# A change to a kernel

A Trainium2 kernel in raw Bass. Each change is traced through the code before it is run; then its result is given, and at the end why.

## The inputs

From the reference program:

~~~python
kernel_name = 'mk_prb_d1_jaxref_r4_f7dfc9'
_drawn_inputs = setup_inputs
def setup_inputs(seed: int=0):
    np.random.seed(seed)
    _w = jnp.asarray
    def _L0_attn_setup():
        import jax, jax.numpy as jnp
        import numpy as np
        B, S, D, H = (2, 512, 512, 16)
        HD = D // H
        def _alibi_slopes(num_heads):
            ratio = 2.0 ** (-8.0 / num_heads)
            return ratio ** jnp.arange(1, num_heads + 1, dtype=jnp.float32)
        key = jax.random.key(seed)
        ks = jax.random.split(key, 9)
        sd = 1.0 / np.sqrt(D)
        inp = {'x': jax.random.normal(ks[0], (B, S, D), dtype=jnp.float32)}
        for i, name in enumerate(['Wq', 'Wk', 'Wv', 'Wo']):
            inp[name] = jax.random.normal(ks[1 + i], (D, D), dtype=jnp.float32) * sd
        for i, name in enumerate(['bq', 'bk', 'bv', 'bo']):
            inp[name] = jax.random.normal(ks[5 + i], (D,), dtype=jnp.float32) * 0.02
        return inp
    _L0_attn_in = _L0_attn_setup()
    def _L0_ffn_setup():
        import jax, jax.numpy as jnp
        import numpy as np
        E = 8
        TOP_K = 2
        D = 512
        F_E = 2048 // E
        EPS = 1e-06
        SCALE = E / TOP_K
        key = jax.random.key(seed)
        ks = jax.random.split(key, 6)
        B, S = (2, 512)
        std = 0.02
        return {'hidden_states': jax.random.normal(ks[0], (B, S, D), jnp.float32), 'router_w': jax.random.normal(ks[1], (E, D), jnp.float32) * std, 'norm_w': jnp.ones((D,), jnp.float32), 'gate_w': jax.random.normal(ks[2], (E, D, F_E), jnp.float32) * std, 'up_w': jax.random.normal(ks[3], (E, D, F_E), jnp.float32) * std, 'down_w': jax.random.normal(ks[4], (E, F_E, D), jnp.float32) * std}
    _L0_ffn_in = _L0_ffn_setup()
    _d = {'L0_attn_x': _L0_attn_in['x'], 'L0_attn_Wq': _L0_attn_in['Wq'], 'L0_attn_bq': _L0_attn_in['bq'], 'L0_attn_Wk': _L0_attn_in['Wk'], 'L0_attn_bk': _L0_attn_in['bk'], 'L0_attn_Wv': _L0_attn_in['Wv'], 'L0_attn_bv': _L0_attn_in['bv'], 'L0_attn_Wo': _L0_attn_in['Wo'], 'L0_attn_bo': _L0_attn_in['bo'], 'L0_ffn_router_w': _L0_ffn_in['router_w'], 'L0_ffn_norm_w': _L0_ffn_in['norm_w'], 'L0_ffn_gate_w': _L0_ffn_in['gate_w'], 'L0_ffn_up_w': _L0_ffn_in['up_w'], 'L0_ffn_down_w': _L0_ffn_in['down_w']}
    _x0 = _d['L0_attn_x']
    _d['L0_attn_x'] = jax.random.normal(jax.random.fold_in(jax.random.key(seed), 1), (2, 2048, 512), dtype=_x0.dtype)
    del _x0
    return _d
def setup_inputs(seed=0):
    import zlib
    import numpy as np
    out = dict(_drawn_inputs(seed))
    spreads = {'L0_ffn_norm_w': (1.0, 0.2)}
    factors = {'L0_attn_bq': 8.0, 'L0_attn_bk': 8.0, 'L0_attn_bv': 3.213, 'L0_attn_bo': 3.144}
    for name, (base, spread) in spreads.items():
        noise = np.random.default_rng([zlib.crc32(name.encode()), seed]).standard_normal(out[name].shape)
        drawn = base * np.exp(spread * noise) if base else spread * noise
        out[name] = jnp.asarray(drawn.astype(out[name].dtype))
    for name, factor in factors.items():
        out[name] = (out[name] * factor).astype(out[name].dtype)
    return out
~~~

## The kernel

This version passes the check below. Parts that the changes do not touch are left out, as marked.

~~~python
from contextlib import ExitStack
import concourse.bass as bass
from concourse import mybir
F32 = mybir.dt.float32
F32R = mybir.dt.float32r
BF16 = mybir.dt.bfloat16
I32 = mybir.dt.int32
U32 = mybir.dt.uint32
ACT = mybir.ActivationFunctionType
ALU = mybir.AluOpType
AX = mybir.AxisListType
P = 128
B, S, D, H = 2, 2048, 512, 16
HD = D // H
E, TOP_K = 8, 2
F = 2048 // E
T = B * S
TT = T // P
QT = S // P
KD = D // P
KF = F // P
CH = 512
TPC = CH // P
NCH = T // CH
G = D // P
HPG = P // HD
NH = B * H
NMT = (TOP_K * T + E * (P - 1)) // P
LN_EPS, RMS_EPS = 1e-5, 1e-6
MOE_SCALE = E / TOP_K
SCALE = float(HD) ** -0.5
NEG = -float(2 ** 100)
ROW_BIAS, ROW_MAX, ROWS = 96, 98, 100
S_UNITS = [(qc, kt) for qc in range(S // CH) for kt in range(TPC * (qc + 1))]
NS = len(S_UNITS)
M_WIDE = 512
M_PARTS = S // M_WIDE
M_UNITS = [(qt, part) for qt in range(QT) for part in range((qt * P) // M_WIDE + 1)]
NM = len(M_UNITS)
M_SLOTS = NM + 1
def s_span(u):
    qc, kt = S_UNITS[u]
    q0 = max(CH * qc, P * kt)
    return q0, CH * (qc + 1) - q0
def m_span(m):
    qt, part = M_UNITS[m]
    k0 = part * M_WIDE
    return k0, min((qt + 1) * P, k0 + M_WIDE) - k0
LAST_UNIT = [max(u for u in range(NS) if S_UNITS[u][0] == qc) for qc in range(S // CH)]
FULL_WHOLE = [u for u, (qc, kt) in enumerate(S_UNITS) if kt < TPC * qc and kt % TPC == TPC - 1][::2]
SPLIT = [s_span(u)[1] > 2 * P and u not in FULL_WHOLE for u in range(NS)]
NSPLIT = sum(SPLIT)
PV_LAG = 6
LOW_LAG = 2
M_END = 0.8
def attend_order():
    total, m_total = sum(s_span(u)[1] for u in range(NS)), sum(m_span(m)[1] for m in range(NM))
    order, m, done, m_done, w_at = [], 0, 0, 0, None
    for u in range(NS):
        order.append(("S", u, 0))
        done += s_span(u)[1]
        if SPLIT[(u - LOW_LAG) % NS]:
            order.append(("L", (u - LOW_LAG) % NS, int(u < LOW_LAG)))
        while m < NM and m_done <= done / (M_END * total) * m_total:
            order.append(("M", m, 0))
            m_done += m_span(m)[1]
            m += 1
            if m == NM:
                order.append(("X", 0, 0))
                w_at = u + 2
        if u == w_at:
            order.append(("W", 0, 0))
        order.append(("V", (u - PV_LAG) % NS, int(u < PV_LAG)))
        if (u - PV_LAG - 1) % NS in LAST_UNIT:
            order.append(("O", LAST_UNIT.index((u - PV_LAG - 1) % NS), int(u < PV_LAG + 1)))
    return order
ATTEND = attend_order()
HEADS_RING = 3
P_RING = 8
M_BUFS, S_BUFS = 4, 2
LOOPS = (NH - 2) // HEADS_RING
assert LOOPS * HEADS_RING == NH - 2
def low_count(h, u):
    return NSPLIT * h + sum(SPLIT[:u + 1])
VS = 3 * HD
STEPS_PER_PAIR = 34
class Links:
    def __init__(self, eng, sem):
        self.eng, self.sem, self.base, self.n = eng, sem, 0, 0
    def __call__(self, ins):
        self.n += 1
        ins.then_inc(self.sem, 1)
        self.eng.wait_ge(self.sem, self.base + self.n)
def attention_and_experts(nc, x, Wq, bq, Wk, bk, Wv, bv, Wo, bo, rwT, nw, gate_w, up_w, down_w,
                          cst, rows, alibi, spread, token_pairs, no_pairs, no_rows, out):
    with ExitStack() as top:
        def dram(name, shape, dt):
            return nc.dram_tensor(name, shape, dt).ap()
        q_hi_d, q_lo_d = dram("q_hi_d", [B, D, S], F32), dram("q_lo_d", [B, D, S], F32)
        k_hi_d, k_lo_d = dram("k_hi_d", [B, D, S], F32), dram("k_lo_d", [B, D, S], F32)
        ctx_d = dram("ctx_d", [B * D, S], F32)
        weight_sums_d = dram("weight_sums_d", [NH, S], F32)
        inverse_d = dram("inverse_d", [2, NH, S], F32)
        bias_d = dram("bias_d", [H, 2, S], F32)
        xn_d = dram("xn_d", [T + P, D], F32)
        list_d = dram("list_d", [NMT * P, 2], I32)
        v_d = dram("v_d", [B, H, P, QT * VS], F32)
        def sb(ctx, name, shape, dt):
            return ctx.enter_context(nc.sbuf_tensor(name, shape, dt))
        def ps(ctx, name, shape, dt=F32):
            return ctx.enter_context(nc.psum_tensor(name, shape, dt))
        def sem(ctx, name):
            return ctx.enter_context(nc.semaphore(name))
        consts = sb(top, "consts", [P, 5, P], F32)
        ident, triu, ones = consts[:, 0, :], consts[:, 3, :], consts[:, 4, :]
        mask_r = sb(top, "mask_r", [P, 3, P], BF16)
        ident_r, mask_m, mask_s = mask_r[:, 0, :], mask_r[:, 1, :], mask_r[:, 2, :]
        rows_c = sb(top, "rows_c", [P, E + NMT + 1], F32)
        top_val = sb(top, "top_val", [P, TT, 8], F32)
        top_idx = sb(top, "top_idx", [P, TT, 8], U32)
        slot = sb(top, "slot", [P, TT, TOP_K], U32)
        tile_expert = sb(top, "tile_expert", [1, NMT + 1], I32)
        project(nc, sb, ps, sem, locals())
        attend(nc, sb, ps, sem, locals())
        with ExitStack() as late:
            lists = sb(late, "lists", [P, NMT, 2], I32)
            w_hi = sb(late, "gu_hi", [P, E, KD, 2 * F], F32R)
            w_lo = sb(late, "gu_lo", [P, E, KD, 2 * F], F32R)
            output(nc, sb, ps, sem, locals())
            experts(nc, sb, ps, sem, locals())
def project(nc, sb, ps, sem, t):
    x = t["x"]
    consts, mask_r, ident = t["consts"], t["mask_r"], t["ident"]
    top_val, top_idx = t["top_val"], t["top_idx"]
    NJ = 2 * G + TPC
    BANKS = 4
    QK_RING = 4
    with ExitStack() as ctx:
        w_raw = sb(ctx, "w_raw", [P, KD, D], F32)
        w_hi = sb(ctx, "w_hi", [P, 3, KD, D], F32R)
        w_lo = sb(ctx, "w_lo", [P, 3, KD, D], F32R)
        rw_raw = sb(ctx, "rw_raw", [P, KD, E], F32)
        nw_col = sb(ctx, "nw_col", [P, KD], F32)
        rw = sb(ctx, "rw", [P, KD, 2 * E], F32R)
        b_col = sb(ctx, "b_col", [P, 2, G], F32)
        bv_row = sb(ctx, "bv_row", [P, D], F32)
        al_raw = sb(ctx, "al_raw", [H, CH], F32)
        al = sb(ctx, "al", [H, 2, CH], F32R)
        xs = sb(ctx, "xs", [P, 2, TPC, D], F32)
        x_hi = sb(ctx, "x_hi", [P, 2, KD, CH], F32R)
        x_lo = sb(ctx, "x_lo", [P, 2, KD, CH], F32R)
        qk_hi = sb(ctx, "qk_hi", [P, QK_RING, CH], F32R)
        qk_lo = sb(ctx, "qk_lo", [P, QK_RING, CH], F32R)
        v_raw = sb(ctx, "v_raw", [P, TPC, D], F32)
        v_rows = sb(ctx, "v_rows", [P, 2, H, TPC, VS], F32R)
        squares = sb(ctx, "squares", [P, D], F32)
# ... lines 157 to 205 left out
        N_SMALL = 10
        block = ctx.enter_context(nc.Block())
        def x_rows(c):
            return x[bass.ds(c * CH, CH), :].rearrange("(j p) d -> p j d", p=P)
        @block.sync
        def _(sp):
            sp.dma_start(xs[:, 0], x_rows(0)).then_inc(x_loaded[0], 16)
            for dst, src in ((consts[:, :, :], t["cst"].rearrange("p (a n) -> p a n", a=5)),
# ... lines 214 to 222 left out
                sp.dma_start(dst, src).then_inc(small_loaded, 16)
            for w, name in enumerate(("Wq", "Wk", "Wv")):
                if w:
                    sp.wait_ge(w_split, w)
# ... lines 227 to 256 left out
            with nc.sync.Fori(0, NCH // 2 - 1) as i:
                chunk(2 * i, 0, True)
                chunk(2 * i + 1, 1, True)
            chunk(NCH - 2, 0, False)
            chunk(NCH - 1, 1, False)
            sp.wait_ge(small_loaded, 16 * N_SMALL)
            sp.wait_ge(al_stored, 16 * (S // CH))
# ... lines 264 to 280 left out
            def v_low(c, par, j):
                pool.wait_ge(v_high_ready, TPC * c + j + 1)
                nc.gpsimd.tensor_tensor(v_rows[:, par, :, j, 2 * HD:VS], v_raw[:, j].rearrange("p (h w) -> p h w", h=H),
                                        v_rows[:, par, :, j, 0:HD].bitcast(F32), ALU.subtract).then_inc(v_low_ready, 1)
# ... lines 285 to 290 left out
        def _(act):
            def w_high(w):
                act.wait_ge(w_raw_loaded, 16 * (w + 1))
                nc.scalar.activation(w_hi[:, w], w_raw[:, :, :], ACT.Copy).then_inc(w_hi_done, 1)
            def deviation(c):
                act.wait_ge(ve_ready, c + 1)
                nc.scalar.activation(sd[:, :], ve[:, :], ACT.Sqrt).then_inc(sd_ready, 1)
            def square_sums(c, par):
                for j in range(TPC):
                    act.wait_ge(xn_ready, TPC * c + j + 1)
                    act.wait_ge(ssq_ready, TPC * c + j + 1)
                    nc.scalar.activation(squares[:, :], xs[:, par, j], ACT.Square,
                                         accum_out=ssq[:, j:j + 1]).then_inc(ssq_ready, 1)
            def router_root(c):
                act.wait_ge(ms_ready, c + 1)
                nc.scalar.activation(rsd[:, :], ms[:, :], ACT.Sqrt).then_inc(rsd_ready, 1)
            def x_high(c, par, k):
                act.wait_ge(xt_ready, KD * c + k + 1)
                nc.scalar.activation(x_hi[:, par, k], xt[:, k % 2], ACT.Copy).then_inc(xh_ready, 1)
            def qk_high(c, g):
                act.wait_ge(pj_ready, NJ * c + g + 1)
                act.wait_ge(qk_stored[g % QK_RING], 32 * (2 * G // QK_RING * c + g // QK_RING + 1))
                nc.scalar.activation(qk_hi[:, g % QK_RING], pj[:, g % BANKS], ACT.Identity,
                                     bias=b_col[:, g // G, g % G:g % G + 1]).then_inc(qk_hi_ready, 1)
            def v_high(c, par, j):
                act.wait_ge(pj_used, BANKS + NJ * c + 2 * G + j + 1)
                if j == 0:
                    act.wait_ge(v_stored[par], 16 * (c // 2 + 1))
                nc.scalar.activation(v_rows[:, par, :, j, 0:HD], v_raw[:, j].rearrange("p (h w) -> p h w", h=H),
                                     ACT.Copy).then_inc(v_high_ready, 1)
# ... lines 321 to 350 left out
            chunk(NCH - 2, 0, True)
            chunk(NCH - 1, 1, False)
        @block.vector
        def _(dve):
            step = Links(dve, dve_step)
            def inverse_root(out, var, root):
                step(nc.vector.reciprocal(out, root))
                step(nc.vector.tensor_tensor(newton[:, :], out, out, ALU.mult))
                step(nc.vector.tensor_tensor(newton[:, :], newton[:, :], var, ALU.mult))
                step(nc.vector.tensor_scalar(newton[:, :], newton[:, :], -0.5, 1.5, ALU.mult, ALU.add))
                step(nc.vector.tensor_tensor(out, out, newton[:, :], ALU.mult))
            def norm_stats(c, par):
                dve.wait_ge(x_loaded[par], 16 * (c // 2 + 1))
                for j in range(TPC):
                    last = nc.vector.bn_stats(stats[:, j], xs[:, par, j])
                step(last)
                nc.vector.memset(pad[:, :], 0.0)
                for j in range(TPC):
                    last = nc.vector.bn_aggr(mv[:, j], stats[:, j])
                step(last)
                nc.vector.tensor_scalar(ve[:, :], mv[:, :, 1], LN_EPS, None, ALU.add).then_inc(ve_ready, 1)
            def normalise(c, par):
                dve.wait_ge(sd_ready, c + 1)
                inverse_root(rstd[:, :], ve[:, :], sd[:, :])
                for j in range(TPC):
                    nc.vector.tensor_scalar(xs[:, par, j], xs[:, par, j], mv[:, j, 0:1], rstd[:, j:j + 1],
                                            ALU.subtract, ALU.mult).then_inc(xn_ready, 1)
            def mean_square(c):
                dve.wait_ge(ssq_ready, 1 + TPC * (c + 1))
                nc.vector.tensor_scalar(ms[:, :], ssq[:, :], 1.0 / D, RMS_EPS, ALU.mult, ALU.add).then_inc(ms_ready, 1)
            def router_scale(c, par):
                dve.wait_ge(rsd_ready, c + 1)
                inverse_root(rms[:, par], ms[:, :], rsd[:, :])
            def w_low(w):
                dve.wait_ge(w_hi_done, w + 1)
                nc.vector.tensor_tensor(w_lo[:, w], w_raw[:, :, :], w_hi[:, w].bitcast(F32),
                                        ALU.subtract).then_inc(w_split, 1)
            def x_low(c, par, k):
                dve.wait_ge(xh_ready, KD * c + k + 1)
                nc.vector.tensor_tensor(x_lo[:, par, k], xt[:, k % 2], x_hi[:, par, k].bitcast(F32),
                                        ALU.subtract).then_inc(xl_ready, 1)
            def qk_low(c, g):
                dve.wait_ge(qk_hi_ready, 2 * G * c + g + 1)
                nc.vector.scalar_tensor_tensor(qk_lo[:, g % QK_RING], pj[:, g % BANKS], b_col[:, g // G, g % G:g % G + 1],
                                               qk_hi[:, g % QK_RING].bitcast(F32), ALU.add,
                                               ALU.subtract).then_inc(pj_used, 1)
            def keep_values(c, j):
                dve.wait_ge(pj_ready, NJ * c + 2 * G + j + 1)
                dve.wait_ge(v_low_ready, TPC * c + j + 1)
                nc.vector.tensor_tensor(v_raw[:, j], pj[:, j % BANKS], bv_row[:, :], ALU.add).then_inc(pj_used, 1)
# ... lines 401 to 460 left out
            chunk(NCH - 2, 0, True)
            chunk(NCH - 1, 1, False)
        @block.tensor
        def _(pe):
            def transpose_x(c, par, k):
                pe.wait_ge(xn_ready, TPC * (c + 1))
                pe.wait_ge(xl_ready, KD * c + k + 1)
                for j in range(TPC):
                    last = nc.tensor.transpose(xt[:, k % 2, j * P:(j + 1) * P], xs[:, par, j, k * P:(k + 1) * P], ident)
                last.then_inc(xt_ready, 1)
            def tile(c, g, pairs):
                pe.wait_ge(pj_used, NJ * c + g + 1)
                for k in range(KD):
                    for n, (lhsT, rhs) in enumerate(pairs(k)):
                        last = nc.tensor.matmul(pj[:, g % BANKS], lhsT, rhs, start=(k == 0 and n == 0),
                                                stop=(k == KD - 1 and n == 2))
                last.then_inc(pj_ready, 1)
            def qk_tile(c, par, g):
                w, cols = g // G, slice((g % G) * P, (g % G + 1) * P)
                tile(c, g, lambda k: ((w_hi[:, w, k, cols], x_hi[:, par, k]), (w_hi[:, w, k, cols], x_lo[:, par, k]),
                                      (w_lo[:, w, k, cols], x_hi[:, par, k])))
            def v_tile(c, par, j):
                rows = slice(j * P, (j + 1) * P)
                tile(c, 2 * G + j, lambda k: ((x_hi[:, par, k, rows], w_hi[:, 2, k]), (x_hi[:, par, k, rows], w_lo[:, 2, k]),
                                              (x_lo[:, par, k, rows], w_hi[:, 2, k])))
            def router_tiles(c, par):
                pe.wait_ge(r_used, c + 1)
                for j in range(TPC):
                    rows = slice(j * P, (j + 1) * P)
                    for k in range(KD):
                        for n, part in enumerate((x_hi, x_lo)):
                            last = nc.tensor.matmul(pr[:, 2 * E * j:2 * E * (j + 1)], part[:, par, k, rows], rw[:, k],
                                                    start=(k == 0 and n == 0), stop=(k == KD - 1 and n == 1))
                last.then_inc(r_ready, 1)
# ... lines 495 to 514 left out
            chunk(NCH - 2, 0, True)
            chunk(NCH - 1, 1, False)
def attend(nc, sb, ps, sem, t):
    ident, ident_r, mask_m, mask_s = t["ident"], t["ident_r"], t["mask_m"], t["mask_s"]
    with ExitStack() as ctx:
# ... lines 520 to 550 left out
        o_ps = ps(ctx, "o_ps", [P, 2, CH])
# ... lines 552 to 575 left out
        ST_DMAS = 8
        QCS = S // CH
        block = ctx.enter_context(nc.Block())
        def low_operands(u):
            w = s_span(u)[1]
            return (probs_lo[:, u % P_RING, 0:w], probs[:, u % P_RING, 0:w], probs_hi[:, u % P_RING, 0:w].bitcast(F32))
        def transposed(d, n):
            return d[bass.ds(n // H, 1), bass.ds((n % H) * HD, HD), :].rearrange("a r n -> (a r) n")
        @block.sync
        def _(sp):
            sp.dma_start(pairs[:, :, :, :].rearrange("p a k c -> p (a k c)"), t["token_pairs"]).then_inc(ids_loaded, 16)
            def load(n, r, first=False):
                k_hi, k_lo = transposed(t["k_hi_d"], n), transposed(t["k_lo_d"], n)
                q_hi, q_lo = transposed(t["q_hi_d"], n), transposed(t["q_lo_d"], n)
# ... lines 590 to 599 left out
            def place_maxima(n, r):
                sp.wait_ge(m_rows_ready, n + 1)
                for part in range(2):
                    dst = q_st[ROW_MAX + part:ROW_MAX + part + 1, r, :].bitcast(F32).rearrange("o (a b) -> o a b", a=QT)
                    sp.dma_start(dst, m_rows[:, part, :].bitcast(F32)).then_inc(m_placed, 16)
            def store_context(n, qc):
                sp.wait_ge(o_added, 2 + QCS * n + qc + 1)
                at = slice(qc * CH, (qc + 1) * CH)
                sp.dma_start(t["ctx_d"][bass.ds(n * HD, HD), at], high_sums[0:HD, qc % 2, :]).then_inc(ctx_stored[qc % 2], 16)
                sp.dma_start(t["weight_sums_d"][bass.ds(n, 1), at], high_sums[HD:HD + 1, qc % 2, :]).then_inc(ctx_stored[qc % 2], 16)
            load(0, 0, first=True)
            load(1, 1, first=True)
# ... lines 612 to 615 left out
            def step_n(n, r, load_ahead=True, maxima=True, before=True):
                if load_ahead:
                    if before:
                        sp.wait_ge(pv_done, P_RING + NS * n)
                    load((n + 2) % NH, (r + 2) % HEADS_RING)
                for kind, u, back in ATTEND:
                    if kind == "O" and (before or not back):
                        store_context(n - back, u)
                    if maxima and kind == "W":
                        place_maxima(n + 1, (r + 1) % HEADS_RING)
            step_n(0, 0, before=False)
            with nc.sync.Fori(0, LOOPS) as i:
                for k in range(1, HEADS_RING + 1):
                    step_n(HEADS_RING * i + k, k % HEADS_RING)
            step_n(NH - 1, (NH - 1) % HEADS_RING, load_ahead=False, maxima=False)
            store_context(NH - 1, QCS - 1)
            for p in range(2):
# ... lines 633 to 638 left out
        def _(pool):
# ... lines 640 to 645 left out
            def low_part(n, u):
                pool.wait_ge(p_ready, S_BUFS + NS * n + u + 1)
                nc.gpsimd.tensor_tensor(*low_operands(u), ALU.subtract).then_inc(lo_ready, 1)
            def list_tokens(tiles):
                for a in tiles:
                    for k in range(TOP_K):
                        nc.gpsimd.indirect_dma_start(
                            out=t["list_d"], out_offset=bass.IndirectOffsetOnAxis(ap=t["slot"][:, a, k:k + 1], axis=0),
                            in_=pairs[:, a, k, :], in_offset=None).then_inc(listed, 16)
            def step_n(n, tiles=(), before=True):
                for kind, u, back in ATTEND:
                    if back and not before:
                        continue
                    if kind == "L":
                        low_part(n - back, u)
                    if kind == "O" and tiles:
                        list_tokens(tiles[:5])
                        tiles = tiles[5:]
            pool.wait_ge(slots_ready, 1)
            first = TT // 2 + 3
            list_tokens(range(0, 5))
            step_n(0, tiles=range(5, first), before=False)
            with nc.gpsimd.Fori(0, LOOPS) as i:
                for k in range(1, HEADS_RING + 1):
# ... lines 670 to 676 left out
        def _(act):
# ... lines 678 to 683 left out
            def weights(n, u):
                w = s_span(u)[1]
                act.wait_ge(s_ready, NS * n + u + 1)
                act.wait_ge(pv_done, NS * n + u + 1)
                scores = s_ps[:, u % S_BUFS, CH - w:CH]
                if SPLIT[u]:
                    nc.scalar.activation(probs_hi[:, u % P_RING, 0:w], scores, ACT.Exp, scale=SCALE)
                nc.scalar.activation(probs[:, u % P_RING, 0:w], scores, ACT.Exp, scale=SCALE).then_inc(p_ready, 1)
            def take_sums(n, qc):
                act.wait_ge(pv_done, P_RING + NS * n + LAST_UNIT[qc] + 1)
                act.wait_ge(ctx_stored[qc % 2], 32 * (QCS // 2 * n + qc // 2 + 1))
                nc.scalar.activation(high_sums[:, qc % 2, :], o_ps[0:2 * HD, qc % 2, :], ACT.Copy).then_inc(o_copied, 1)
            def step_n(n, before=True):
                for kind, u, back in ATTEND:
                    if kind == "S":
                        weights(n, u)
                    if kind == "O" and (before or not back):
                        take_sums(n - back, u)
            step_n(0, before=False)
            with nc.scalar.Fori(1, NH) as n:
                step_n(n)
            take_sums(NH - 1, QCS - 1)
        @block.vector
        def _(dve):
            step = Links(dve, dve_step)
            V = nc.vector
            def take_maximum(n, m):
                qt, part = M_UNITS[m]
                w = m_span(m)[1]
                dve.wait_ge(m_scored, M_SLOTS * n + m + 1)
                V.tensor_reduce(m_part[:, part, qt:qt + 1], m_ps[:, m % M_BUFS, 0:w], AX.X, ALU.max).then_inc(m_taken, 1)
            def fold_maxima(n):
                dve.wait_ge(m_taken, M_SLOTS * n + NM)
                V.tensor_reduce(m_max[:, :], m_part[:, :, :].rearrange("p a q -> p q a"), AX.X, ALU.max).then_inc(m_taken, 1)
            def maxima_rows(n, placed_before):
                dve.wait_ge(m_scored, M_SLOTS * n + NM + 1)
                if placed_before:
                    dve.wait_ge(m_placed, 32 * n)
                src = m_ps[0:QT, NM % M_BUFS, 0:P]
                step(V.tensor_copy(m_rows[:, 0], src))
                V.tensor_tensor(m_rows[:, 1], src, m_rows[:, 0].bitcast(F32), ALU.subtract).then_inc(m_rows_ready, 1)
            def add_sums(n, qc):
                dve.wait_ge(o_copied, QCS * n + qc + 1)
                high = high_sums[0:HD, qc % 2, :]
                V.tensor_tensor(high, o_ps[2 * HD:VS, qc % 2, :], high, ALU.add).then_inc(o_added, 1)
            def place_tokens():
                numbers, firsts = t["rows_c"][:, 0:E], t["rows_c"][0:1, E:]
# ... lines 731 to 751 left out
                step(last)
                step(V.tensor_scalar(padded_i[:, :], so_far[:, TT - 1, :], float(P - 1), None, ALU.add))
                shift = P.bit_length() - 1
                step(V.tensor_scalar(padded_i[:, :], padded_i[:, :], shift, shift, ALU.logical_shift_right,
                                     ALU.logical_shift_left))
                step(V.tensor_copy(padded[:, :], padded_i[:, :]))
                step(V.tensor_tensor_scan(ends[:, :], t["ones"][:, 0:E], padded[:, :], 0.0, ALU.mult, ALU.add))
                step(V.tensor_tensor(starts[:, :], ends[:, :], padded[:, :], ALU.subtract))
                step(V.tensor_tensor(base[:, :, :], so_far[:, :, :], counts[:, 1], ALU.subtract))
                step(V.tensor_tensor(base[:, :, :], base[:, :, :], counts[:, 0], ALU.add))
                step(V.tensor_tensor(base[:, :, :], base[:, :, :], starts[:, :].unsqueeze(1).to_broadcast([P, TT, E]), ALU.add))
                for k in range(TOP_K):
                    last = V.tensor_tensor(hot[:, k], hot[:, k], base[:, :, :], ALU.mult)
                step(last)
                for k in range(TOP_K):
                    last = V.tensor_reduce(slot_f[:, :, k], hot[:, k], AX.X, ALU.add)
                step(last)
                step(V.tensor_copy(slot_tile_i[:, :, :], slot_f[:, :, :]))
                step(V.tensor_scalar(slot_tile_i[:, :, :], slot_tile_i[:, :, :], shift, None, ALU.logical_shift_right))
                step(V.tensor_copy(slot_tile[:, :, :], slot_tile_i[:, :, :]))
                step(V.tensor_scalar(slot_f[:, :, :], slot_f[:, :, :], float(NMT), None, ALU.mult))
                step(V.tensor_scalar(slot_tile[:, :, :], slot_tile[:, :, :], float(P * NMT - 1), None, ALU.mult))
                V.tensor_tensor(t["slot"][:, :, :], slot_f[:, :, :], slot_tile[:, :, :], ALU.subtract).then_inc(slots_ready, 1)
                step(V.tensor_tensor(passed[:, :, :], firsts.unsqueeze(2).to_broadcast([1, NMT + 1, E]),
                                     ends[0:1, :].unsqueeze(1).to_broadcast([1, NMT + 1, E]), ALU.is_ge))
                step(V.tensor_reduce(te_f[:, :], passed[:, :, :], AX.X, ALU.add))
                V.tensor_scalar(t["tile_expert"][:, :], te_f[:, :], float(E - 1), None, ALU.min)
            V.memset(q_st[ROW_BIAS:P, 0, :].bitcast(F32), 1.0).then_inc(q_ones, 1)
            place_tokens()
            step(V.memset(m_part[:, :, :], NEG))
            for m in range(NM):
                take_maximum(0, m)
            fold_maxima(0)
            maxima_rows(0, False)
            def step_n(n, maxima=True, before=True):
                for kind, u, back in ATTEND:
                    if back and not before:
                        continue
                    if kind == "O":
                        add_sums(n - back, u)
                    if maxima and kind == "M":
                        take_maximum(n + 1, u)
                    if maxima and kind == "X":
                        fold_maxima(n + 1)
                    if maxima and kind == "W":
                        maxima_rows(n + 1, True)
            step_n(0, before=False)
            start = step.n
            per = 1
            with nc.vector.Fori(0, LOOPS) as i:
                for k in range(1, HEADS_RING + 1):
                    n = HEADS_RING * i + k
                    step.base, step.n = start + (n - 1) * per, 0
                    step_n(n)
                    assert step.n == per, step.n
            step_n(NH - 1, maxima=False)
            add_sums(NH - 1, QCS - 1)
        @block.tensor
        def _(pe):
            def maximum_tile(n, r, m, first=False):
                qt, part = M_UNITS[m]
                k0, w = m_span(m)
                if m >= M_BUFS:
                    pe.wait_ge(m_taken, M_SLOTS * n + m - M_BUFS + 1)
                elif not first:
                    pe.wait_ge(m_rows_ready, n)
                for c0 in range(0, w, CH):
                    cw = min(CH, w - c0)
                    diagonal = k0 + c0 + cw == (qt + 1) * P
                    last = nc.tensor.matmul(m_ps[:, m % M_BUFS, c0:c0 + cw], q_st[0:ROW_MAX, r, qt * P:(qt + 1) * P],
                                            k_st[0:ROW_MAX, r, k0 + c0:k0 + c0 + cw], start=True, stop=not diagonal)
                    if diagonal:
                        last = nc.tensor.matmul(m_ps[:, m % M_BUFS, c0 + cw - P:c0 + cw], ident_r, mask_m,
                                                start=False, stop=True)
                last.then_inc(m_scored, 1)
            def transpose_maxima(n):
                pe.wait_ge(m_taken, M_SLOTS * (n + 1))
                nc.tensor.transpose(m_ps[0:QT, NM % M_BUFS, 0:P], m_max[:, :], ident).then_inc(m_scored, 1)
            def score_tile(n, r, u):
                qc, kt = S_UNITS[u]
                q0, w = s_span(u)
                more = max(0, 2 * P - w)
                diagonal = q0 == kt * P
                pe.wait_ge(p_ready, NS * n + u + 1)
                last = nc.tensor.matmul(s_ps[:, u % S_BUFS, CH - w - more:CH], k_st[0:ROWS, r, kt * P:(kt + 1) * P],
                                        q_st[0:ROWS, r, q0 - more:q0 + w], start=True, stop=not diagonal)
                if diagonal:
                    last = nc.tensor.matmul(s_ps[:, u % S_BUFS, CH - w:CH - w + P], ident_r, mask_s, start=False, stop=True)
                last.then_inc(s_ready, 1)
            def value_products(n, r, u):
                qc, kt = S_UNITS[u]
                q0, w = s_span(u)
                if kt == 0:
                    pe.wait_ge(o_added, QCS * n + qc + 1)
                at = slice(q0 - qc * CH, CH)
                place = u % P_RING
                if SPLIT[u]:
                    pe.wait_ge(lo_ready, low_count(n, u))
                    nc.tensor.matmul(o_ps[0:VS, qc % 2, at], v_split[:, r, kt, :], probs_hi[:, place, 0:w],
                                     start=(kt == 0), stop=True, skip_group_check=True)
                    last = nc.tensor.matmul(o_ps[0:VS, qc % 2, at], v_split[:, r, kt, :], probs_lo[:, place, 0:w],
                                            start=False, stop=True, skip_group_check=True)
                else:
                    pe.wait_ge(p_ready, S_BUFS + NS * n + u + 1)
                    last = nc.tensor.matmul(o_ps[0:VS, qc % 2, at], v_split[:, r, kt, :].bitcast(F32), probs[:, place, 0:w],
                                            start=False, stop=True, skip_group_check=True)
                last.then_inc(pv_done, 1)
            pe.sem_inc(pv_done, P_RING)
            pe.wait_ge(hot_ready, 1)
            hot2 = both[:, :, :].rearrange("p t e -> p (t e)")
            nc.tensor.matmul(o_ps[:, 1, 0:TT * E], t["triu"], hot2, start=True, stop=True)
            nc.tensor.matmul(o_ps[:, 1, TT * E:2 * TT * E], t["ones"], hot2, start=True, stop=True).then_inc(counted, 1)
            pe.wait_ge(st_loaded[0], 16 * ST_DMAS)
            pe.wait_ge(q_ones, 1)
            for m in range(NM):
                maximum_tile(0, 0, m, first=True)
            transpose_maxima(0)
            pe.wait_ge(counts_taken, 1)
            pe.wait_ge(q_more_ones, HEADS_RING - 1)
            def step_n(n, r, st_round=None, before=True):
                maxima = st_round is not None
                r1 = (r + 1) % HEADS_RING
                pe.wait_ge(m_placed, 32 * (n + 1))
                if maxima:
                    pe.wait_ge(st_loaded[r1], 16 * ST_DMAS * st_round)
                for kind, u, back in ATTEND:
                    if kind == "S":
                        score_tile(n, r, u)
                    if kind == "V" and not back:
                        value_products(n, r, u)
                    if kind == "V" and back and before:
                        value_products(n - 1, (r - 1) % HEADS_RING, u)
                    if maxima and kind == "M":
                        maximum_tile(n + 1, r1, u)
                    if maxima and kind == "W":
                        transpose_maxima(n + 1)
            step_n(0, 0, st_round=1, before=False)
            with nc.tensor.Fori(0, LOOPS) as i:
                for k in range(1, HEADS_RING + 1):
                    step_n(HEADS_RING * i + k, k % HEADS_RING, st_round=i + (k + 1) // HEADS_RING + 1)
            step_n(NH - 1, (NH - 1) % HEADS_RING)
            for kind, u, back in ATTEND:
                if back and kind == "V":
                    value_products(NH - 1, (NH - 1) % HEADS_RING, u)
def output(nc, sb, ps, sem, t):
    UW = 2 * P
    TPU = UW // P
    NU = T // UW
    X_RING = 4
    KH = KD // 2
    assert NU == 2 * E
    w_hi, w_lo = t["w_hi"], t["w_lo"]
    with ExitStack() as ctx:
        wo_hi = sb(ctx, "wo_hi", [P, G, D], F32R)
        wo_lo = sb(ctx, "wo_lo", [P, G, D], F32R)
        bo_row = sb(ctx, "bo_row", [P, D], F32)
        spread = sb(ctx, "spread", [2 * H, D], F32R)
        inv_st = sb(ctx, "inv_st", [2 * H, 2, UW], F32R)
        sums = sb(ctx, "sums", [P, 2, G, UW], F32)
        ctx_hi = sb(ctx, "ctx_hi", [P, 2, G, UW], F32R)
        ctx_lo = sb(ctx, "ctx_lo", [P, 2, G, UW], F32R)
        xb = sb(ctx, "xb", [P, X_RING, TPU, D], F32)
        w_raw = sb(ctx, "gu_raw", [P, 2, KH, 2 * F], F32)
        wo_raw = xb[:, 2:4].rearrange("p r j n -> p (r j) n")
        inv, spread_raw = xb[:, 1, 0, :], xb[0:2 * H, 1, 1, :]
        inv_hi, inv_lo = (c[:, 1].rearrange("p g n -> p (g n)")[:, 0:NH * S // P] for c in (ctx_hi, ctx_lo))
        inv_ps = ps(ctx, "inv_ps", [P, 2, G, UW])
        out_ps = ps(ctx, "out_ps", [P, 2, TPU, D])
        small_loaded = sem(ctx, "o_small_loaded")
        wo_loaded = sem(ctx, "wo_loaded")
        lists_loaded = sem(ctx, "lists_loaded")
        wo_hi_ready = sem(ctx, "wo_hi_ready")
        wo_ready = sem(ctx, "wo_ready")
        weight_sums_loaded = sem(ctx, "weight_sums_loaded")
        inverted = sem(ctx, "inverted")
        inv_hi_ready = sem(ctx, "inv_hi_ready")
        inv_ready = sem(ctx, "inv_ready")
        inv_stored = sem(ctx, "inv_stored")
        inv_loaded = [sem(ctx, f"inv_loaded{p}") for p in range(2)]
        sums_loaded = [sem(ctx, f"sums_loaded{p}") for p in range(2)]
        x_loaded = [sem(ctx, f"ox_loaded{p}") for p in range(X_RING)]
        w_loaded = [sem(ctx, f"w_loaded{p}") for p in range(2)]
        w_hi_ready = sem(ctx, "gu_hi_ready")
        w_lo_ready = sem(ctx, "gu_lo_ready")
        spread_ready = sem(ctx, "spread_ready")
        inv_spread = sem(ctx, "inv_spread")
        ctx_ready = sem(ctx, "ctx_ready")
        hi_ready = sem(ctx, "ctx_hi_ready")
        lo_ready = sem(ctx, "ctx_lo_ready")
        xb_ready = sem(ctx, "xb_ready")
        projected = sem(ctx, "projected")
        taken = sem(ctx, "taken")
        stored = [sem(ctx, f"stored{p}") for p in range(X_RING)]
        block = ctx.enter_context(nc.Block())
        @block.sync
        def _(sp):
            rows_of = lambda d: d.rearrange("n (a b) -> (n a) b", b=NH * S // P)
            def columns(u):
                return u // (NU // B), bass.ds((u % (NU // B)) * UW, UW)
            def load_sums(u, par):
                b, at = columns(u)
                sp.dma_start(sums[:, par], t["ctx_d"][bass.ds(b * D, D), at].rearrange("(g p) n -> p g n", p=P)).then_inc(sums_loaded[par], 16)
            def load_inverses(u, par):
                b, at = columns(u)
                for part in range(2):
                    sp.dma_start(inv_st[part * H:(part + 1) * H, par, :].bitcast(F32),
                                 t["inverse_d"][part, bass.ds(b * H, H), at]).then_inc(inv_loaded[par], 16)
            def x_rows(d, u):
                return d[bass.ds(u * UW, UW), :].rearrange("(j p) d -> p j d", p=P)
            def load_x(u, r):
                sp.dma_start(xb[:, r], x_rows(t["x"], u)).then_inc(x_loaded[r], 16)
            def load_weights(e, half):
                for part, name in enumerate(("gate_w", "up_w")):
                    src = t[name][bass.ds(e, 1), half * KH * P:(half + 1) * KH * P, :]
                    sp.dma_start(w_raw[:, half, :, part * F:(part + 1) * F],
                                 src.rearrange("a (k p) f -> p (a k) f", p=P)).then_inc(w_loaded[half], 16)
# ... lines 968 to 973 left out
            sp.wait_ge(inv_ready, 1)
            for part, src in enumerate((inv_hi, inv_lo)):
                sp.dma_start(rows_of(t["inverse_d"][part]), src.bitcast(F32)).then_inc(inv_stored, 16)
            sp.wait_ge(inv_stored, 32)
# ... lines 978 to 1013 left out
            def add_bias(u, r):
                pool.wait_ge(x_loaded[r], 16 * (u // X_RING + 1))
                for j in range(TPU):
                    nc.gpsimd.tensor_tensor(xb[:, r, j], xb[:, r, j], bo_row[:, :], ALU.add).then_inc(xb_ready, 1)
            def place(w, e, r):
                half = r % 2
                return w[:, bass.ds(e, 1), half * KH:(half + 1) * KH, :].rearrange("p a k f -> p (a k) f")
# ... lines 1021 to 1034 left out
            def high(u, r):
                act.wait_ge(ctx_ready, u + 1)
                act.wait_ge(projected, u + 1)
                nc.scalar.activation(ctx_hi[:, r % 2], sums[:, r % 2], ACT.Copy).then_inc(hi_ready, 1)
# ... lines 1039 to 1046 left out
        def _(dve):
            V = nc.vector
# ... lines 1049 to 1059 left out
            def context(u, r):
                dve.wait_ge(sums_loaded[r % 2], 16 * (u // 2 + 1))
                dve.wait_ge(inv_spread, u + 1)
                V.tensor_tensor(sums[:, r % 2], sums[:, r % 2], inv_ps[:, r % 2], ALU.mult).then_inc(ctx_ready, 1)
                dve.wait_ge(hi_ready, u + 1)
                V.tensor_tensor(ctx_lo[:, r % 2], sums[:, r % 2], ctx_hi[:, r % 2].bitcast(F32), ALU.subtract).then_inc(lo_ready, 1)
            def take(u, r):
                dve.wait_ge(projected, 2 + u + 1)
                dve.wait_ge(xb_ready, TPU * (u + 1))
                for j in range(TPU):
                    V.tensor_tensor(xb[:, r, j], out_ps[:, r % 2, j], xb[:, r, j], ALU.add).then_inc(taken, 1)
            def unit(u, r, ahead=True):
                if ahead:
                    context(u + 1, r + 1)
                take(u, r)
# ... lines 1075 to 1081 left out
        def _(pe):
            def spread_inverses(u, r, first=False):
                pe.wait_ge(inv_loaded[r % 2], 32 * (u // 2 + 1))
                if not first:
                    pe.wait_ge(ctx_ready, u - 1)
                for g in range(G):
                    last = nc.tensor.matmul(inv_ps[:, r % 2, g], spread[:, g * P:(g + 1) * P], inv_st[:, r % 2, :],
                                            start=True, stop=True)
                last.then_inc(inv_spread, 1)
            def project_unit(u, r):
                pe.wait_ge(lo_ready, u + 1)
                pe.wait_ge(taken, TPU * (u + 1))
                for j in range(TPU):
                    rows = slice(j * P, (j + 1) * P)
                    for g in range(G):
                        for n, (lhs, w) in enumerate(((ctx_hi, wo_hi), (ctx_hi, wo_lo), (ctx_lo, wo_hi))):
                            last = nc.tensor.matmul(out_ps[:, r % 2, j], lhs[:, r % 2, g, rows], w[:, g, :],
                                                    start=(g == 0 and n == 0), stop=(g == G - 1 and n == 2))
                last.then_inc(projected, 1)
# ... lines 1101 to 1112 left out
def experts(nc, sb, ps, sem, t):
    ident, tile_expert, lists = t["ident"], t["tile_expert"], t["lists"]
    w_hi, w_lo, out = t["w_hi"], t["w_lo"], t["out"]
    with ExitStack() as ctx:
# ... lines 1117 to 1150 left out
        def over_tiles(engine, step):
            loops = (NMT - 3) // 2
            with engine.Fori(0, loops) as i:
                for p in range(2):
                    step(2 * i + p, p, NMT)
            for tile in range(2 * loops, NMT):
                step(tile, tile % 2, NMT - tile)
        @block.sync
        def _(sp):
            for p in range(2):
                sp.wait_ge(xg_loaded[p], 16)
            for e in range(E):
                sp.dma_start(w_down[:, e], t["down_w"][e].rearrange("(k p) n -> p k n", p=P)).then_inc(w_down_loaded, 16)
        @block.gpsimd
        def _(pool):
            def hold():
                pool.sem_inc(held, 1)
            def fetch(n, p):
                pool.wait_ge(x_turned, n + 1)
                hold()
                nc.gpsimd.tensor_copy(row_in[:, p:p + 1], lists[:, bass.ds(n, 1), 0]).then_inc(row_in_ready, 1)
                pool.wait_ge(row_in_ready, n + 1)
                hold()
                nc.gpsimd.indirect_dma_start(out=xg[:, p, :], out_offset=None, in_=t["xn_d"],
                                             in_offset=bass.IndirectOffsetOnAxis(ap=row_in[:, p:p + 1], axis=0)
                                             ).then_inc(xg_loaded[p], 16)
            def take_shares(n, p):
                nc.gpsimd.tensor_copy(row_out[:, p:p + 1], lists[:, bass.ds(n, 1), 0])
                nc.gpsimd.tensor_copy(share[:, p:p + 1], lists[:, bass.ds(n, 1), 1].bitcast(F32)).then_inc(share_ready, 1)
            def add_rows(n, p):
                pool.wait_ge(share_ready, n + 1)
                pool.wait_ge(y_scaled, 2 + n + 1)
                hold()
                nc.gpsimd.indirect_dma_start(out=out, out_offset=bass.IndirectOffsetOnAxis(ap=row_out[:, p:p + 1], axis=0),
                                             in_=y[:, p, :], in_offset=None, compute_op=ALU.add).then_inc(added, 16)
# ... lines 1186 to 1191 left out
            def step(n, p, left):
                add_rows(n, p)
                if left > 4:
                    fetch(n + 4, p)
                if left > 1:
                    take_shares(n + 1, 1 - p)
                pool.wait_ge(added, 16 * (n + 1))
# ... lines 1199 to 1206 left out
            def high(n, p):
                act.wait_ge(x_turned, 2 + n + 1)
                act.wait_ge(h_ready, n + 1)
                nc.scalar.activation(x_hi[:, p], xt_ps[:, p], ACT.Copy).then_inc(x_hi_ready, 1)
            def half_tanh(n, p):
                act.wait_ge(h_ready, 2 + n + 1)
                act.wait_ge(inner_ready, n + 1)
                nc.scalar.activation(th[:, p], h_ps[:, p, 0:F], ACT.Tanh, scale=0.5).then_inc(th_ready, 1)
            def scale(n, p):
                act.wait_ge(y_made, 2 + n + 1)
                act.wait_ge(share_ready, n + 1)
                nc.scalar.activation(y[:, p], y_ps[:, p], ACT.Copy, scale=share[:, p:p + 1]).then_inc(y_scaled, 1)
# ... lines 1219 to 1222 left out
            def step(n, p, left):
                if left > 1:
                    half_tanh(n + 1, 1 - p)
                if left > 2:
                    high(n + 2, p)
                scale(n, p)
            over_tiles(nc.scalar, step)
        @block.vector
        def _(dve):
            V = nc.vector
            def low(n, p):
                dve.wait_ge(x_hi_ready, n + 1)
                V.tensor_tensor(x_lo[:, p], xt_ps[:, p], x_hi[:, p].bitcast(F32), ALU.subtract).then_inc(x_lo_ready, 1)
            def gate(n, p):
                dve.wait_ge(th_ready, n + 1)
                V.scalar_tensor_tensor(gated[:, p], th[:, p], 1.0, h_ps[:, p, 0:F], ALU.add, ALU.mult).then_inc(gated_ready, 1)
                dve.wait_ge(gated_ready, n + 1)
                dve.wait_ge(inner_turned, n + 1)
                V.scalar_tensor_tensor(inner[:, p], gated[:, p], 0.5, h_ps[:, p, F:2 * F], ALU.mult, ALU.mult).then_inc(inner_ready, 1)
            def take_turned(n, p):
                dve.wait_ge(inner_turned, 2 + n + 1)
                dve.wait_ge(y_made, n + 1)
                V.tensor_copy(inner_t[:, p], it_ps[:, p, 0:F].rearrange("p (k n) -> p k n", k=KF)).then_inc(inner_t_ready, 1)
# ... lines 1246 to 1250 left out
            def step(n, p, left):
                take_turned(n, p)
                if left > 1:
                    gate(n + 1, 1 - p)
                if left > 2:
                    low(n + 2, p)
            over_tiles(nc.vector, step)
        @block.tensor
        def _(pe):
            def expert_of(n):
                return pe.value_load(tile_expert[0:1, bass.ds(n, 1)], min_val=0, max_val=E - 1)
            def turn_rows(n, p):
                pe.wait_ge(xg_loaded[p], 16 * (n // 2 + 1))
                pe.wait_ge(x_lo_ready, n + 1)
                for k in range(KD):
                    last = nc.tensor.transpose(xt_ps[:, p, k], xg[:, p, k * P:(k + 1) * P], ident)
                last.then_inc(x_turned, 1)
            def gate_up(n, p):
                e = expert_of(n)
                pe.wait_ge(x_lo_ready, 2 + n + 1)
                pe.wait_ge(inner_ready, n + 1)
                for k in range(KD):
                    for m, (lhs, w) in enumerate(((x_hi, w_hi), (x_hi, w_lo), (x_lo, w_hi))):
                        rhs = w[:, bass.ds(e, 1), k, :].rearrange("p a f -> p (a f)")
                        last = nc.tensor.matmul(h_ps[:, p], lhs[:, p, k], rhs, start=(k == 0 and m == 0),
                                                stop=(k == KD - 1 and m == 2))
                last.then_inc(h_ready, 1)
            def turn_inner(n, p):
                pe.wait_ge(inner_ready, 2 + n + 1)
                pe.wait_ge(inner_t_ready, n + 1)
                for k in range(KF):
                    last = nc.tensor.transpose(it_ps[:, p, k * P:(k + 1) * P], inner[:, p, k * P:(k + 1) * P], ident)
                last.then_inc(inner_turned, 1)
            def down(n, p):
                e = expert_of(n)
                pe.wait_ge(w_down_loaded, 16 * E)
                pe.wait_ge(inner_t_ready, 2 + n + 1)
                pe.wait_ge(y_scaled, n + 1)
                for k in range(KF):
                    rhs = w_down[:, bass.ds(e, 1), k, :].rearrange("p a n -> p (a n)")
                    last = nc.tensor.matmul(y_ps[:, p], inner_t[:, p, k], rhs, start=(k == 0), stop=(k == KF - 1))
                last.then_inc(y_made, 1)
# ... lines 1293 to 1297 left out
            def step(n, p, left):
                if left > 1:
                    gate_up(n + 1, 1 - p)
                turn_inner(n, p)
                if left > 2:
                    turn_rows(n + 2, p)
                down(n, p)
            over_tiles(nc.tensor, step)
def kernel(**inputs):
# ... lines 1307 to 1312 left out
    def columns(a):
        return np.ascontiguousarray(a.reshape(KD, P, -1).transpose(1, 0, 2).reshape(P, -1))
    arrays = {
# ... lines 1316 to 1322 left out
        "rows": np.tile(np.concatenate([np.arange(E), P * np.arange(NMT + 1)]).astype(f32), (P, 1)),
        "alibi": ((2.0 ** (-8.0 / H)) ** np.arange(1, H + 1)[:, None] * np.arange(1 - S, 1)[None, :] / SCALE).astype(f32),
        "spread": np.tile(np.arange(H)[:, None] == np.arange(D)[None, :] // HD, (2, 1)).astype(f32),
# ... lines 1326 to 1329 left out
    }
    nc = bacc.Bacc("TRN2", target_bir_lowering=False, num_devices=1)
    args = {n: nc.dram_tensor(f"in_{n}", a.shape, mybir.dt.from_np(a.dtype), kind="ExternalInput").ap()
            for n, a in arrays.items()}
    args["out"] = nc.dram_tensor("out", (T + P, D), F32, kind="ExternalOutput").ap()
# ... lines 1335 to 1338 left out
~~~

## The check

Each version is built for the chip and then run in the instruction-level simulator with its race detector on. The run must end, and the outputs must be finite and agree with the reference within bounds. A version can fail by a data race, a semaphore race, a deadlock, NaN or inf, wrong values, a read of memory that it has not written, or a refusal by the build. The simulator fills memory that was never written with NaN and refuses most reads of bytes that still belong to an earlier tile.

## Change 1, to the kernel above

~~~diff
--- before.py
+++ after.py
@@ -47,8 +47,8 @@
     k0 = part * M_WIDE
     return k0, min((qt + 1) * P, k0 + M_WIDE) - k0
 LAST_UNIT = [max(u for u in range(NS) if S_UNITS[u][0] == qc) for qc in range(S // CH)]
-FULL_WHOLE = [u for u, (qc, kt) in enumerate(S_UNITS) if kt < TPC * qc and kt % TPC == TPC - 1][::2]
-SPLIT = [s_span(u)[1] > 2 * P and u not in FULL_WHOLE for u in range(NS)]
+FULL_WHOLE = []
+SPLIT = [False for u in range(NS)]
 NSPLIT = sum(SPLIT)
 PV_LAG = 6
 LOW_LAG = 2
~~~

### Trace

1. The diff, line by line:
   - `FULL_WHOLE = []` empties the list of full units computed unsplit.
   - `SPLIT = [False ...]` turns every unit into an unsplit one. `NSPLIT` becomes 0. It touches `ATTEND` ("L" entries), `low_count`, `weights`, `low_part` and `value_products`, hence `probs_hi`, `probs_lo`, `lo_ready` and the matmul flags on `o_ps`.

2. Schedule. NS = 4+8+12+16 = 40 units. `if SPLIT[(u - LOW_LAG) % NS]` is never true, so no "L" entry exists. S, M, X, W, V and O entries depend on `s_span` and `m_span` only and stay. `STEPS_PER_PAIR` and `per` do not depend on `SPLIT`.

3. Do any waits lose their increments? `lo_ready` in attend was raised only by `low_part`, now never called. Its printed waiter sits in the `if SPLIT[u]` arm of `value_products`, never emitted. Both sides leave together. The pool loop's `step_n` emits nothing without tiles; lines 670 to 676 are left out, so the rest of that loop cannot be read.

4. Is `probs` ordered in the unsplit arm? ACT writes slot u%8 after `pv_done >= 40n+u+1`. With 8 added at the start, that means all products up to eight units back are finished. PE waits `p_ready >= 2+40n+u+1`, and past the initial 2 only the plain Exp increments `p_ready`. For n=0, u=0 it is 3; for n=1, u=0 it is 43; for n=31, u=39 it is 1282. Each names exactly its own unit. `probs_hi` and `probs_lo` now have no printed reader or writer. No race here.

5. Operands: `v_split[...].bitcast(F32)` against `probs[:, place, 0:w]` was already used for narrow units (w of 256 or 128) and the old `FULL_WHOLE` ones. Width 512 in fp32 fills one 2 KiB bank, which a matmul may write. The operands are legal.

6. Who opens the accumulation on `o_ps`? The split arm had `start=(kt == 0)`. Unit kt=0 of each qc has w=512 and was not in `FULL_WHOLE` (3 modulo 4 only), so it was split and cleared the bits. The unsplit arm reads `start=False, stop=True, skip_group_check=True` for every unit. Now no value product has start=True.

7. Trip n=0, qc=0, bank 0, kt=0: rows 0:96, columns 0:512, start=False. Per the Trainium skill's PSUM page, such a matmul overwrites where the written bit is clear and adds where it is set. What the bits of this bank hold after `project` depends on placement not printed. This trip alone could come out right or polluted.

8. Trip n=0, qc=1, bank 1. Before it, PE put the `triu` product at columns 0:256 and the `ones` product at 256:512, both start=True. The second clears the whole bank's bits and then sets 256:512. At kt=0 columns 0:256 are overwritten, but 256:512 are added onto token counts. This is already wrong in `high_sums`.

9. Trip n=0, qc=2, bank 0 again. PE waits `o_added >= 3`, and with the initial 2 that means qc=0 has been read. Vector and Scalar accesses neither clear data nor bits in `o_ps`; `take_sums` and `add_sums` only read it. All 512 columns of rows 0:96 have their bits set from qc=0, so qc=2 adds onto the finished sums of qc=0. qc=3 adds onto qc=1.

10. Middle and last trips. Head 1, qc=0 adds onto head 0's qc=0 plus qc=2. By n=31, qc=3 bank 1 holds 64 accumulated chunks and the counts.

11. Does the division hide it? Row HD of `high_sums` is the weight sum and accumulates too, so the result is (c0+c2)/(s0+s2), a mixture over other queries and heads rather than the softmax average. It is not the required row. The size stays finite: exponentials below the row maximum, added 64 times, give a positive sum and a finite inverse.

12. Could NaN come first? Only if the bank 0 bits were set over bytes filled with NaN. A bank with clear bits is overwritten, and bits left by `project` matmuls lie over finite products. How tensor release treats PSUM bytes is not shown, so NaN or a stale-read refusal stays possible but unproven.

13. PE waits, bank conflicts: `o_added` for kt==0 and `counts_taken` before the first step still separate readers from the writer in each bank. No hang or collision follows.

14. Weighing: the missing start on every value group corrupts the attention on every schedule, with finite numbers. Wrong values are the forecast; NaN or a stale read through bank 0 ranks behind.

Verdict before the run: it gives wrong values (chance of passing: 3 in 100).

### Result

The version read memory that it had not written, or went out of bounds.

~~~text
RuntimeError: Attempt to read data for psum tensor o_ps (id: 6) accessed memory that's potentially conflicting with
  - pr (line 111, 
~~~

## Trying a fix

Step 6 found this fault: no value product opens its group with `start=True`. The message's `o_ps` (id 6) conflicts with `pr`, named with line 111 before the text is cut: the stale accumulation of steps 7 and 12. Each `kt == 0` product must overwrite its bank.

~~~diff
--- before.py
+++ after.py
@@ -855,5 +855,5 @@
                     pe.wait_ge(p_ready, S_BUFS + NS * n + u + 1)
                     last = nc.tensor.matmul(o_ps[0:VS, qc % 2, at], v_split[:, r, kt, :].bitcast(F32), probs[:, place, 0:w],
-                                            start=False, stop=True, skip_group_check=True)
+                                            start=(kt == 0), stop=True, skip_group_check=True)
                 last.then_inc(pv_done, 1)
             pe.sem_inc(pv_done, P_RING)
~~~

Every `kt == 0` unit is 512 columns wide, so its `start=True` overwrites rows 0:96 of the whole bank, and the narrower units then add. The preceding `o_added` wait already protects the finished sums. No semaphore count or allocation changes. The remaining risk is the omitted Pool code or a tolerance on unsplit arithmetic; both look small, since this arm was already used and the build reached simulation. Chance of passing: 90 in 100.

The patched version passed the check.

The pass confirms that the missing start was the fault. It does not show which `o_ps` bank met `pr`, and the patched version was not run on a chip. The patch cures the fault; every unit stays unsplit, and the printed lines show no other place to mend. The forecast's "the narrower units then add" leaves some units out: at qc=1, kt=1 the width is still 512, and that unit adds too.

## Why change 1 failed

By the Trainium skill's PSUM page, a matmul without start adds wherever the written bit is set, so it reads its destination; the check refuses bytes of an earlier tile. Before the change, the split arm's `start=(kt == 0)` protected every later unsplit product of the group. By the same page a chip would be harmed too: bits persist, so bank 1 adds onto token counts in columns 256:512, and each later chunk adds onto an earlier one (not run).

The trace in hindsight. The misjudgement is in steps 7, 12 and 14. Step 7 left bank 0 as "could come out right or polluted". Step 12 called a stale read "possible but unproven", because "How tensor release treats PSUM bytes is not shown", though the check states that reads of bytes of an earlier tile are refused. Step 14 then ranked a failure seen only in the outputs above a refusal that can be met at the first product.

The printed indices pointed there. `project` likely uses four banks through `pj[:, g % BANKS]`, two through `xt[:, k % 2]`, and one for `pr`: seven of eight. `attend` likely uses M_BUFS + S_BUFS + 2 = 8, so at least one `o_ps` bank overlaps a `project` bank, and by the printed lines only bank 1 is rewritten first by `o_ps` matmuls. The declarations of all but `o_ps` are left out, and placement in bank 0 is likely rather than printed.

Steps 8 to 10 describe a real second effect of the same missing start. The patched version does not have it, since each group now opens with start. The counts in steps 4, 9 and 10 recount correctly.

To carry over. When a change moves the first matmul of an accumulation group to another branch, check that branch's start flag. If it is False and no earlier matmul with start opens the group, the product adds onto whatever lies under the set bits. Bytes of an earlier tensor make the checker refuse the read before any value is compared; old sums of the same tensor, under `skip_group_check=True` as here, give wrong values.
